# A change to a kernel

A Trainium2 kernel in raw Bass. Each change is traced through the code before it is run; then its result is given, and at the end why.

## The inputs

From the reference program:

~~~python
kernel_name = 'mk_audio_tower_d2_tok_audfeat512_r4_b7d00c'
~~~

The reference program's inputs, by name, type and shape:

~~~text
x: float32 [64, 256, 23]
L0_tok_W: float32 [128, 115]
L0_tok_b: float32 [128]
L0_tok_gamma: float32 [128]
L0_tok_beta: float32 [128]
L0_attn_W_proj: float32 [128, 128, 4]
L0_attn_W_filt: float32 [128, 128, 3]
L0_ffn_Wg: float32 [128, 8]
L0_ffn_W1: float32 [8, 128, 256]
L0_ffn_b1: float32 [8, 256]
L0_ffn_W2: float32 [8, 256, 128]
L0_ffn_b2: float32 [8, 128]
L1_attn_wq: float32 [128, 128]
L1_attn_bq: float32 [128]
L1_attn_wk: float32 [128, 128]
L1_attn_bk: float32 [128]
L1_attn_wv: float32 [128, 128]
L1_attn_bv: float32 [128]
L1_attn_wg: float32 [128, 128]
L1_attn_bg: float32 [128]
L1_ffn_Wg: float32 [128, 8]
L1_ffn_bg: float32 [8]
L1_ffn_W1: float32 [8, 128, 512]
L1_ffn_b1: float32 [8, 512]
L1_ffn_W2: float32 [8, 512, 128]
L1_ffn_b2: float32 [8, 128]
~~~

## The kernel

This version passes the check below. Parts that the changes do not touch are left out, as marked.

~~~python
from contextlib import ExitStack
import concourse.bass as bass
from concourse import mybir
FP32 = mybir.dt.float32
BF16 = mybir.dt.bfloat16
I32 = mybir.dt.int32
ALU = mybir.AluOpType
ACT = mybir.ActivationFunctionType
AX = mybir.AxisListType
B, T_IN, D_IN = 64, 256, 23
CTX = 5
L = T_IN - CTX + 1
HALF = L // 2
NT = 2 * B
TOK = B * L
F = 128
QT = 4
QN = QT * HALF
QF = QT * F
NQ = NT // QT
PATCH = CTX * D_IN
EPS = 1e-5
STAGES = 3
PAD = 3 * HALF
E = 8
TOPK = L * 2 // E
F0 = 256
F1 = 512
HEADS = 8
HD = F // HEADS
# ... lines 31 to 34 left out
RB = 256
# ... lines 36 to 44 left out
    def __init__(self, eng, sem, at=0, per=0, base=0):
        self.eng, self.sem, self.n, self.start = eng, sem, 0, at * per + base
# ... lines 47 to 51 left out
    def link(self, ins):
        self.sig(ins)
        self.wait()
class Tools:
    def __init__(self, nc, top):
        self.nc, self.top = nc, top
    def sem(self, name):
        return self.top.enter_context(self.nc.semaphore(name))
    def sb(self, ctx, name, shape, dt=FP32):
        return ctx.enter_context(self.nc.sbuf_tensor(name, list(shape), dt))
    def ps(self, ctx, name, dt=FP32):
        return ctx.enter_context(self.nc.psum_tensor(name, [128, 2048 // (4 if dt == FP32 else 2)], dt))
def tdnn(nc, k, d, ident, small, bn, fm, filt_dram):
    ctx = ExitStack()
    with ctx:
# ... lines 67 to 73 left out
        nhalf = k.sb(ctx, "nhalf", [F, 1])
# ... lines 75 to 80 left out
        consts = k.sem("consts")
# ... lines 82 to 96 left out
        def _(sp):
# ... lines 98 to 103 left out
            with sp.Fori(0, NQ // U) as i:
                for u in range(U):
                    sp.wait_ge(win_copied, i * U + u + 1)
                    for b in range(2):
                        at = d["x"][bass.ds((i * U + u) * (2 * T_IN * D_IN) + b * T_IN * D_IN, 1)]
                        src = bass.AP(at.tensor, at.offset, [[D_IN, HALF], [HALF * D_IN, 2], [1, PATCH]])
# ... lines 110 to 133 left out
        def _(act):
# ... lines 135 to 140 left out
            with act.Fori(0, NQ // U) as i:
# ... lines 142 to 144 left out
                for u in range(U):
                    act.wait_ge(y_done, i * U + u + 1)
                    apart(act)
                    act.activation(fm[:, bass.ds((i * U + u) * QN, QN)], p_y[u][:, 0:QN], ACT.Relu).then_inc(relu_done, 1)
        @block.gpsimd
        def _(pool):
            pool.memset(nhalf[:, :], -0.5).then_inc(nhalf_set, 1)
            pool.memset(filt[:, 0, :, 0:HALF], 0.0).then_inc(nhalf_set, 1)
            pool.memset(filt[:, 1, :, L:PAD], 0.0).then_inc(filt_zero, 1)
            pool.wait_ge(nhalf_set, 2)
            pool.wait_ge(bn_step, 2)
            pool.tensor_tensor(out=rs[:, 1:2], in0=rs[:, 0:1], in1=nhalf[:, :], op=ALU.pow).then_inc(rstd_done, 1)
        @block.vector
        def _(dve):
            for u in range(U):
                dve.memset(patch[:, u, :, PATCH:PATCH + 1], 1.0).then_inc(ones_set, 1)
            with dve.Fori(0, NQ) as i:
                dve.wait_ge(relu_done, i + 1 + U)
                dve.bn_stats(stats[:, bass.ds(i * 6, 6)], fm[:, bass.ds(i * QN, QN)]).then_inc(ones_set, 1)
# ... lines 164 to 167 left out
            dve.wait_ge(consts, 80)
# ... lines 169 to 172 left out
def first_norm(nc, k, d, ident, bn, fm, fm_rev, h0_dram):
    ctx = ExitStack()
    with ctx:
# ... lines 176 to 183 left out
        nhalf = k.sb(ctx, "nhalf_b", [HALF, QT])
# ... lines 185 to 195 left out
        xt_done = k.sem("xt_done")
# ... lines 197 to 200 left out
        def _(sp):
            with sp.Fori(0, NQ // U) as i:
                for u in range(U):
                    sp.wait_ge(ht_copied, i * U + u + 1 + U)
                    sp.dma_start(h0_dram[:, bass.ds((i * U + u) * QF, QF)], ht[:, u, :]).then_inc(h0_out[u], 16)
# ... lines 206 to 208 left out
        def _(pe):
            with pe.Fori(0, NQ // U) as i:
# ... lines 211 to 216 left out
                for u in range(U):
# ... lines 218 to 222 left out
                    m.then_inc(xt_done, 1)
        @block.scalar
        def _(act):
# ... lines 226 to 228 left out
            with act.Fori(0, NQ // U) as i:
                for u in range(U):
                    act.activation(hn[:, u, :], fm[:, bass.ds((i * U + u) * QN, QN)], ACT.Identity,
                                   bias=bn[:, 1:2], scale=bn[:, 0:1]).then_inc(hn_ready, 1)
# ... lines 233 to 236 left out
                for u in range(U):
                    act.wait_ge(xt_done, i * U + u + 1)
                    apart(act)
                    act.activation(fm[:, bass.ds((i * U + u) * QN, QN)], p_x[u][:, 0:QN], ACT.Copy).then_inc(fm_copied, 1)
        @block.gpsimd
        def _(pool):
            ch = Chain(pool, pool_step)
            ch.link(pool.memset(nhalf[:, :], -0.5))
            with pool.Fori(0, NQ // U) as i:
                for u in range(U):
# ... lines 247 to 250 left out
                    pool.tensor_tensor(out=lrs[:, u, :], in0=lve[:, u, :], in1=nhalf[:, :], op=ALU.pow).then_inc(rstd_done, 1)
        @block.vector
        def _(dve):
            dve.sem_inc(rev_copied, U)
            with dve.Fori(0, NQ // U) as i:
# ... lines 256 to 271 left out
                for u in range(U):
                    dve.wait_ge(fm_copied, i * U + u + 1)
                    rev = fm_rev[:, bass.ds((i * U + u) * QN, QN)].rearrange("p (j t) -> p j t", j=QT)
                    src = p_x[u][:, 0:QN].rearrange("p (j t) -> p j t", j=QT)[:, :, ::-1]
                    dve.tensor_copy(rev, src).then_inc(rev_copied, 1)
def convolutions(nc, k, d, fm, fm_rev, filt_dram, att_dram):
    ctx = ExitStack()
    with ctx:
# ... lines 280 to 284 left out
        NB = 8
# ... lines 286 to 305 left out
        def _(sp):
            sp.dma_start(w_proj[:, :, :, :], d["w_proj"]).then_inc(w_in, 16)
            with sp.Fori(0, NG) as g:
                for m in range(TILES):
                    s, c = m // (2 * NS), (m % (2 * NS)) * 2
                    kind, first = ((1, 0), (0, 1), (1, 0))[s]
                    at = filt_dram.ap().rearrange("r s c t -> (r s c t)")[
                        bass.ds(g * (CG * PAD) + ((kind * STAGES + s) * F + c) * PAD + first, 1)]
                    src = bass.AP(at.tensor, at.offset, [[1, HALF], [PAD, 2], [1, L]])
                    sp.wait_ge(conv_done, g * TILES + m + 1)
                    sp.dma_start(toep[:, m % TR, :, :], src).then_inc(toep_in[m % TR], 16)
        @block.tensor
        def _(pe):
            pe.wait_ge(w_in, 16)
            with pe.Fori(0, NG) as g:
                for n, (o, bg, half) in enumerate(banks()):
                    pe.wait_ge(proj_copied, g * BANKS + n + 1)
                    src = fm_rev if o else fm
# ... lines 324 to 349 left out
        def _(act):
            act.sem_inc(proj_copied, 4)
            with act.Fori(0, NG) as g:
                for n, (o, bg, half) in enumerate(banks()):
# ... lines 354 to 359 left out
                    src = p_p[n % 4][0:HALF, :].rearrange("t (b k) -> t k b", b=NB)
                    act.activation(dst, src, ACT.Copy).then_inc(proj_copied, 1)
# ... lines 362 to 371 left out
        def _(dve):
            dve.sem_inc(conv_done, TR)
            dve.sem_inc(prod_done, 4)
            with dve.Fori(0, NG) as g:
                for n in range(STEPS):
# ... lines 377 to 381 left out
                    if s < STAGES - 1:
                        dve.tensor_tensor(nxt, y, nxt, ALU.mult).then_inc(prod_done, 1)
# ... lines 384 to 389 left out
def attach_norm(nc, k, d, ident, h0_dram, att_dram, h, xf, s_tok):
    ctx = ExitStack()
    with ctx:
# ... lines 393 to 403 left out
        nhalf = k.sb(ctx, "nhalf_d", [HALF, QT])
        p_f = [k.ps(ctx, f"p_f{r}") for r in range(2)]
        p_x = [k.ps(ctx, f"p_xd{u}") for u in range(U)]
        p_l = [k.ps(ctx, f"p_l{r}") for r in range(2)]
        consts = k.sem("consts_d")
# ... lines 409 to 416 left out
        xt_done = k.sem("xt_done_d")
# ... lines 418 to 423 left out
        def _(sp):
            sp.dma_start(flip[:, :], d["flip"]).then_inc(consts, 16)
            sp.dma_start(wg0[:, :], d["wg0"]).then_inc(consts, 16)
            with sp.Fori(0, NQ // U) as i:
                for u in range(U):
                    sp.wait_ge(joined, i * U + u + 1)
                    sp.dma_start(h0[:, u, :], h0_dram[:, bass.ds((i * U + u) * QF, QF)]).then_inc(quad_in[u], 16)
# ... lines 431 to 434 left out
        def _(pe):
            pe.wait_ge(consts, 32)
            with pe.Fori(0, NQ // U) as i:
                for u in range(U):
# ... lines 439 to 441 left out
                    for j in range(QT):
                        b, half = j // 2, j % 2
# ... lines 444 to 446 left out
                for u in range(U):
# ... lines 448 to 453 left out
                    m.then_inc(xt_done, 1)
# ... lines 455 to 463 left out
        def _(act):
            act.sem_inc(xt_copied, U)
            with act.Fori(0, NQ // U) as i:
                for u in range(U):
# ... lines 468 to 470 left out
                    act.wait_ge(xt_done, n + 1)
                    act.activation(xt[:, u, :], p_x[u][:, 0:QN], ACT.Copy).then_inc(xt_copied, 1)
        @block.gpsimd
        def _(pool):
# ... lines 475 to 477 left out
            with pool.Fori(0, NQ // U) as i:
                pc = Chain(pool, pool_step, i, U, 1)
                for u in range(U):
# ... lines 481 to 483 left out
                    pool.tensor_tensor(out=lrs[:, u, :], in0=lve[:, u, :], in1=nhalf[:, :], op=ALU.pow).then_inc(rstd_done, 1)
                for u in range(U):
# ... lines 486 to 488 left out
                    pool.tensor_copy(xf[:, bass.ds(n * QN, QN)], xt[:, u, :]).then_inc(xf_copied, 1)
        @block.vector
        def _(dve):
            dve.sem_inc(joined, U)
            dve.sem_inc(log_copied, U)
            with dve.Fori(0, NQ // U) as i:
                ch = Chain(dve, dve_step, i, U)
                for u in range(U):
# ... lines 497 to 499 left out
                    dve.tensor_tensor(h[:, bass.ds(n * QF, QF)], p_f[u % 2][0:HALF, :], h0[:, u, :], ALU.add).then_inc(joined, 1)
# ... lines 501 to 517 left out
                for u in range(U):
# ... lines 519 to 521 left out
                    src = p_l[u % 2][0:HALF, 0:QT * E].rearrange("t (b h e) -> t h b e", b=2, h=2)
                    dve.tensor_copy(s_tok[:, :, bass.ds(n * 2, 2), :], src).then_inc(log_copied, 1)
def choose(nc, k, d, ident, h, s_tok, g_tok):
    ctx = ExitStack()
    with ctx:
        BG = 16
        NBG = B // BG
# ... lines 529 to 535 left out
        gate = k.sb(ctx, "gate", [128, NBG, L])
        ones = k.sb(ctx, "ones_e", [128, L])
# ... lines 538 to 540 left out
        p_s = [k.ps(ctx, f"p_s{r}") for r in range(2)]
        p_g = [k.ps(ctx, f"p_g{r}") for r in range(2)]
        p_b = [k.ps(ctx, f"p_b{r}") for r in range(4)]
# ... lines 544 to 546 left out
        probs = k.sem("probs")
# ... lines 548 to 570 left out
        def _(pe):
            pe.wait_ge(probs, 1)
# ... lines 573 to 587 left out
            for n in range(2 * NBG * 4):
                g, half, sub = n // 8, n // 4 % 2, n % 4
# ... lines 590 to 594 left out
        def _(dve):
            ch = Chain(dve, dve_step)
            ch.link(dve.tensor_reduce(mx[:, :], s_flat, AX.X, ALU.max))
            dve.tensor_tensor(s_flat, s_flat, mx[:, :].unsqueeze(2).to_broadcast([HALF, NT, E]), ALU.subtract).then_inc(shifted, 1)
# ... lines 599 to 601 left out
            dve.tensor_tensor(s_flat, s_flat, mx[:, :].unsqueeze(2).to_broadcast([HALF, NT, E]), ALU.mult).then_inc(probs, 1)
# ... lines 603 to 615 left out
            at = TOPK - 1 - 8 * (rounds - 1)
# ... lines 617 to 629 left out
            dve.tensor_tensor(gate[:, :, :], above[:, :, :], st[:, :, :], ALU.mult).then_inc(gates, NBG)
            for half in range(2):
                dve.wait_ge(g_t, half + 1)
                dve.tensor_copy(g_tok[:, half, :, :].rearrange("t b e -> t (b e)"), p_g[half][0:HALF, :])
            for n in range(2 * NBG * 4):
                g, half, sub = n // 8, n // 4 % 2, n % 4
                tiles = h[:, :].rearrange("t (b h f) -> t h b f", h=2, f=F)[:, half, g * BG + sub * 4:g * BG + sub * 4 + 4, :]
                dve.wait_ge(b2_done, n + 1)
                dve.tensor_tensor(tiles, p_b[n % 4][0:HALF, :].rearrange("t (b f) -> t b f", b=4), tiles, ALU.add).then_inc(b2_added, 1)
            dve.wait_ge(b2_added, 2 * NBG * 4)
def mixture0(nc, k, d, h, xf, g_tok):
    ctx = ExitStack()
    with ctx:
# ... lines 643 to 685 left out
        def _(act):
            act.sem_inc(gelu_done, 4)
            act.wait_ge(w_in, 48)
            with act.Fori(0, NQ) as i:
                for e in range(E):
                    n = i * E + e
                    act.wait_ge(w2_done, n + 1)
                    for c in range(CH):
                        act.wait_ge(w1_done, n * 2 + c + 1)
                        act.activation(hid[:, e % 4, c, :], p_1[e % 2][c][:, 0:QN], ACT.Gelu,
                                       bias=b1[:, e, c:c + 1]).then_inc(gelu_done, 1)
        @block.vector
        def _(dve):
            dve.sem_inc(w2_done, 4)
            dve.sem_inc(acc_done, 4)
            with dve.Fori(0, NQ) as i:
# ... lines 702 to 705 left out
                for e in range(E):
# ... lines 707 to 710 left out
                    for j in range(QT):
                        at = bass.ds(i * QF + j * F, F)
                        a = acc[:, j * F:(j + 1) * F]
                        m = dve.scalar_tensor_tensor(h[:, at] if e == E - 1 else a, p_2[e % 4][0:HALF, j * F:(j + 1) * F],
                                                     gq[:, j % 2, j // 2, e:e + 1], h[:, at] if e == 0 else a,
                                                     ALU.mult, ALU.add)
                    m.then_inc(acc_done, 1)
# ... lines 718 to 735 stand in the diff
                    k.sb(ctx, "lve_" + name, [HALF, 2, QT]), k.sb(ctx, "lrs_" + name, [HALF, 2, QT]))
        prep_norm = norm_buffers("p")
# ... lines 738 to 749 stand in the diff
        xrt = k.sb(ctx, "xrt", [F, QN])
        xs = k.sb(ctx, "xs", [HALF, 2, QF])
        lg = k.sb(ctx, "lg", [HALF, QT, E])
# ... lines 753 to 759 left out
        p_b = k.ps(ctx, "p_bq")
        p_s = [k.ps(ctx, f"p_sc{r}") for r in range(2)]
        p_o = [k.ps(ctx, f"p_o{u}") for u in range(2)]
        p_r = k.ps(ctx, "p_r")
        p_l = k.ps(ctx, "p_lr")
        consts = k.sem("consts_g")
        set_up = k.sem("set_up")
        prep_step = k.sem("prep_step")
        route_step = k.sem("route_step")
        pool_prep = k.sem("pool_prep")
        pool_route = k.sem("pool_route")
        var_p = k.sem("var_p")
        var_r = k.sem("var_r")
        rstd_p = k.sem("rstd_p")
        rstd_r = k.sem("rstd_r")
        xn_ready = k.sem("xn_ready_g")
        xt_done = k.sem("xt_done_g")
        xt_copied = k.sem("xt_copied_g")
        q_done = k.sem("q_done")
        q_copied = k.sem("q_copied")
        k_done = k.sem("k_done")
        k_copied = k.sem("k_copied")
        vg_done = k.sem("vg_done")
        v_added = k.sem("v_added")
        silu_done = k.sem("silu_done")
        s_done = k.sem("s_done")
        decayed = k.sem("decayed")
        av_done = k.sem("av_done")
        h3_done = k.sem("h3_done")
        h3_out = [k.sem(f"h3_out{u}") for u in range(2)]
        xr_ready = k.sem("xr_ready")
        xr_done = k.sem("xr_done")
        xr_copied = k.sem("xr_copied")
        lg_done = k.sem("lg_done")
# ... lines 794 to 796 left out
        pre_done = k.sem("pre_done")
        idx_done = k.sem("idx_done")
# ... lines 799 to 811 stand in the diff
                sp.wait_ge(h3_done, q + 1 + 2)
                dst = h3_dram[bass.ds(q * QN, QN), :].rearrange("(j t) f -> t j f", j=QT)
# ... lines 814 to 817 left out
            for u in range(2):
                sp.wait_ge(h3_out[u], 16 * (NQ // 2 + 1))
# ... lines 820 to 826 stand in the diff
                for j in range(QT):
                    m = pe.transpose(p_a[:, j * HALF:(j + 1) * HALF], xn[:, u, j * F:(j + 1) * F], ident[0:HALF, 0:HALF])
                m.then_inc(xt_done, 1)
            def prep_q(q, u):
                pe.wait_ge(xt_copied, q + 1)
                pe.matmul(p_b[:, 0:QN], wq[:, :], xt[:, u, :], start=True, stop=True).then_inc(q_done, 1)
# ... lines 833 to 839 stand in the diff
                    for half in range(2):
                        j = 2 * b + half
                        m = pe.matmul((p_b, p_a)[b][0:HALF, half * 2 * F:(half + 1) * 2 * F],
                                      xt[:, u, j * HALF:(j + 1) * HALF], wvg[:, :], start=True, stop=True)
# ... lines 844 to 872 stand in the diff
                for j in range(QT):
                    m = pe.transpose(p_r[:, j * HALF:(j + 1) * HALF], xr[:, u, j * F:(j + 1) * F], ident[0:HALF, 0:HALF])
                m.then_inc(xr_done, 1)
            def route_logits(q):
# ... lines 877 to 889 stand in the diff
                        m = pe.matmul(to, ones[:, :], hot[:, i, :], start=(j == QT and i == 0), stop=(i == j - 1))
                m.then_inc(pre_done, 1)
            def quad(q, u, prep, route):
                for n in range(NH):
                    scores(q, u, n)
# ... lines 895 to 916 stand in the diff
            prep_v(0, 0)
            quad(0, 0, True, False)
# ... lines 919 to 926 left out
            route_places(NQ - 1)
        @block.scalar
        def _(act):
# ... lines 930 to 951 stand in the diff
                act.activation(xrt[:, :], p_r[:, 0:QN], ACT.Copy).then_inc(xr_copied, 1)
            def route_exp(q):
                act.wait_ge(z_ready, q + 1)
                act.activation(ez[:, :, :], lg[:, :, :], ACT.Exp).then_inc(ez_done, 1)
# ... lines 956 to 971 stand in the diff
            with act.Fori(1, NQ // 2 - 1) as t:
                quad(t * 2, 0, True, True)
                quad(t * 2 + 1, 1, True, True)
            quad(NQ - 2, 0, True, True)
            quad(NQ - 1, 1, False, True)
            route_x(NQ - 1)
# ... lines 978 to 985 stand in the diff
                apart(pool)
                ch = Chain(pool, step, q, 1)
                ch.link(pool.tensor_scalar(lve[:, u, :], lmv[:, u, :, 1], EPS, None, ALU.add))
                pool.tensor_tensor(out=lrs[:, u, :], in0=lve[:, u, :], in1=nhalf[:, :], op=ALU.pow).then_inc(done, 1)
            def send(q, u, t):
                if not (isinstance(q, int) and q == 0):
                    pool.wait_ge(sent[1 - u], (t + u) * 64)
                    pool.sem_inc(xs_free, 1)
                pool.wait_ge(idx_done, q + 2)
                apart(pool)
                for j in range(QT):
# ... lines 997 to 1006 stand in the diff
            quad(0, 0, 0, True, False)
            quad(1, 1, 0, True, True)
# ... lines 1009 to 1013 left out
            rstd(NQ - 1, 1, var_r, route_norm, pool_route, rstd_r)
            send(NQ - 1, 1, NQ // 2 - 1)
            for u in range(2):
# ... lines 1017 to 1028 stand in the diff
                lst, lmv, _, _ = bufs
                for j in range(QT):
                    m = dve.bn_stats(lst[:, u, j, :], src(j))
# ... lines 1032 to 1036 left out
            def normed(u, bufs, src, to):
                _, lmv, _, lrs = bufs
                for j in range(QT):
                    m = dve.tensor_scalar(to[:, u, j * F:(j + 1) * F], src(j), lmv[:, u, j, 0:1], lrs[:, u, j:j + 1],
                                          ALU.subtract, ALU.mult)
                return m
            def prep_stats(q, u):
                stats(Chain(dve, prep_step, q, 1), u, prep_norm, lambda j: h[:, bass.ds(q * QF + j * F, F)], var_p)
            def prep_xn(q, u):
                dve.wait_ge(xt_done, q + 1)
                dve.wait_ge(rstd_p, q + 1)
                apart(dve)
# ... lines 1049 to 1070 stand in the diff
                dve.wait_ge(xr_done, q + 1)
                dve.wait_ge(rstd_r, q + 1)
                normed(u, route_norm, lambda j: h3[:, u, j * F:(j + 1) * F], xr).then_inc(xr_ready, 1)
            def over_e(r):
                return r4[:, r, :].unsqueeze(2).to_broadcast([HALF, QT, E])
            def over_j(c):
# ... lines 1077 to 1083 stand in the diff
                dve.wait_ge(ez_done, q + 1)
                dve.tensor_reduce(r4[:, 1, :], ez[:, :, :], AX.X, ALU.add)
                ch.link(dve.tensor_reduce(r4[:, 2, :], ez[:, :, :], AX.X, ALU.max))
                dve.reciprocal(r4[:, 3, :], r4[:, 1, :])
                ch.link(dve.tensor_tensor(eq[:, :, :], ez[:, :, :], over_e(2), ALU.is_equal))
                dve.tensor_tensor(r4[:, 4, :], r4[:, 2, :], r4[:, 3, :], ALU.mult)
# ... lines 1090 to 1101 stand in the diff
                ch.link(dve.tensor_reduce(r4[:, 0, :], pz[:, :, :], AX.X, ALU.add))
                dve.tensor_copy(idx[:, u, :], r4[:, 0, :]).then_inc(idx_done, 1)
            ROUTE_LINKS = 11
# ... lines 1105 to 1125 stand in the diff
            prep_stats(0, 0)
            prep_xn(0, 0)
            prep_vg(0, 0)
# ... lines 1129 to 1131 left out
                quad(t * 2, 0, t, True, True)
                quad(t * 2 + 1, 1, t, True, True)
            quad(NQ - 2, 0, NQ // 2 - 1, True, True)
# ... lines 1135 to 1143 stand in the diff
    with ctx:
        zeros = k.sb(ctx, "zeros", [128, RB // 128 * F])
# ... lines 1146 to 1152 left out
        consts = k.sem("consts_h")
# ... lines 1154 to 1159 left out
        def _(pool):
            pool.memset(zeros[:, :], 0.0).then_inc(zero_set, 1)
        def rows(ap):
            return ap.rearrange("(p r) f -> p (r f)", p=128)
        @block.sync
        def _(sp):
            sp.dma_start(kk[:, :, :], d["kk"]).then_inc(consts, 16)
            sp.dma_start(v[:, 8, :], d["region"]).then_inc(consts, 16)
            sp.dma_start(v[:, 9, :], d["number"]).then_inc(consts, 16)
            sp.wait_ge(zero_set, 1)
            sp.dma_start(rows(h3_dram[TOK:TOK + RB, :]), zeros[:, :]).then_inc(zero_out, 16)
            sp.dma_start(rows(xs_dram[DUMMY_IN:DUMMY_IN + RB, :]), zeros[:, :]).then_inc(zero_out, 16)
            sp.wait_ge(ends_ready, 1)
            for e in range(E):
                row = sp.value_load(vi[0:1, 0, e:e + 1], min_val=e * REG, max_val=e * REG + TOK)
                sp.dma_start(rows(xs_dram[bass.ds(row, RB), :]), zeros[:, :]).then_inc(zero_out, 16)
            sp.wait_ge(zero_out, 16 * (E + 2))
        @block.vector
        def _(dve):
            ch = Chain(dve, step)
            count, tiles, off, first, ones, last, region, number = (v[:, r, :] for r in (0, 1, 2, 3, 4, 5, 8, 9))
            ch.link(dve.memset(ones, 1.0))
            dve.wait_ge(consts, 48)
# ... lines 1183 to 1208 left out
def mixture1(nc, k, d, ident, tab, xs_dram, h3_dram, out):
    ctx = ExitStack()
    with ctx:
# ... lines 1212 to 1291 left out
        def _(pe):
# ... lines 1293 to 1299 left out
            def first(t, u):
# ... lines 1301 to 1337 left out
        def _(act):
# ... lines 1339 to 1342 left out
            with act.Fori(0, NK // 2) as i:
                for u in range(2):
                    t = i * 2 + u
                    act.wait_ge(y_done, t + 1)
                    for c in range(CH):
                        if c % 2 == 0:
                            act.wait_ge(up_done, t * 2 + c // 2 + 1 + 4)
                        m = act.activation(hid[:, u, c, :], p_u[u][c // 2][:, c % 2 * RB:(c % 2 + 1) * RB], ACT.Relu,
                                           bias=b1e[:, u, c:c + 1])
# ... lines 1352 to 1354 left out
        def _(dve):
# ... lines 1356 to 1362 left out
            def result(t, r4, turn):
# ... lines 1364 to 1373 left out
                dve.tensor_tensor(res[:, r4, :, :], y[:, u, :, :], h3[:, r4, :, :], ALU.add).then_inc(res_done, 1)
# ... lines 1375 to 1388 left out
def audio_tower(nc, d, out):
    top = ExitStack()
    with top:
# ... lines 1392 to 1394 left out
        filt_dram = nc.dram_tensor("filt_dram", [2, STAGES, F, PAD], FP32)
        ident = k.sb(top, "ident", [128, 128])
        small = k.sb(top, "small", [128, 8])
# ... lines 1398 to 1418 left out
        retain_and_route(nc, k, d, ident, small, h, base, xs_dram, h3_dram)
        plan_tiles(nc, k, d, base, tab, xs_dram, h3_dram)
        mixture1(nc, k, d, ident, tab, xs_dram, h3_dram, out)
def constants():
    import numpy as np
    half = F // 2
    freqs = np.float32(10000.0) ** (-np.arange(half, dtype=np.float32) / np.float32(half))
# ... lines 1426 to 1436 stand in the diff
            "number": np.arange(E, dtype=np.float32)[None, :],
            "kk": np.repeat(np.arange(NK, dtype=np.float32), E).reshape(1, NK, E)}
    return {**more, "ident": np.eye(128, dtype=np.float32), "flip": np.eye(HALF, dtype=np.float32)[::-1].copy(), "pe_t": np.ascontiguousarray(pe.T)}
def kernel(**inputs):
    import numpy as np
    import concourse.bacc as bacc
    from concourse.bass_utils import run_bass_kernel_spmd
    a = {n: np.asarray(v) for n, v in inputs.items()}
    rows = constants()
    rows["x"] = a["x"].reshape(-1)
    rows["tok_w"] = np.concatenate([a["L0_tok_W"].T, a["L0_tok_b"][None, :]], axis=0)
    even = rows.pop("even")
    rows["small"] = np.stack([a["L0_tok_gamma"], a["L0_tok_beta"], even, (even == 0).astype(np.float32), a["L1_attn_bq"],
# ... lines 1450 to 1467 left out
    rows = {n: np.ascontiguousarray(v) for n, v in rows.items()}
# ... lines 1469 to 1475 left out
~~~

## The check

Each version is built for the chip and then run in the instruction-level simulator with its race detector on. The run must end, and the outputs must be finite and agree with the reference within bounds. A version can fail by a data race, a semaphore race, a deadlock, NaN or inf, wrong values, a read of memory that it has not written, or a refusal by the build. The simulator fills memory that was never written with NaN and refuses most reads of bytes that still belong to an earlier tile. The race detector takes semaphore waits and drains, with what follows from them, as order. Queue order serves between TensorE's matmuls and transposes, except in the row-tile case below; on another engine it does not order a compute instruction's write after an earlier compute instruction's read, whatever the distance. It also counts as data races, when nothing orders them, two engines on one PSUM bank and 32-partition quadrant, reads included; two matmuls from different row tiles of one tiling mode into one bank and quadrant; and two Pool instructions in which different Q7 cores both read or both write the same 16 partitions, the cores being counted from each operand's start partition. A wait on an engine's compute instruction covers its earlier compute instructions. Most reads of SBUF or PSUM bytes last written under another tensor's name are refused, padding included.

## Change 1, to the kernel above

~~~diff
--- before.py
+++ after.py
@@ -718,18 +718,21 @@
 def retain_and_route(nc, k, d, ident, small, h, base, xs_dram, h3_dram):
     ctx = ExitStack()
     with ctx:
-        W = 3 * HALF
+        HG = 4
+        STEP = [(b, jt, it, g) for b in range(2) for jt, it in ((0, 0), (1, 0), (1, 1)) for g in range(HEADS // HG)]
+        NH = len(STEP)
+        WL = 96
         wq = k.sb(ctx, "wq", [F, F])
         wk = k.sb(ctx, "wk", [F, F])
         wvg = k.sb(ctx, "wvg", [F, 2 * F])
         bvg = k.sb(ctx, "bvg", [HALF, 2 * F])
-        wg1 = k.sb(ctx, "wg1", [F, E])
+        wg1 = k.sb(ctx, "wg1", [F, WL])
         bg1 = k.sb(ctx, "bg1", [HALF, E])
         prio = k.sb(ctx, "prio", [HALF, E])
         before_f = k.sb(ctx, "before_f", [HALF, HALF])
         before = k.sb(ctx, "before", [HALF, HALF], BF16)
         ones = k.sb(ctx, "ones_g", [HALF, HALF], BF16)
-        decay = k.sb(ctx, "decay", [HALF, HEADS, W])
+        decay = k.sb(ctx, "decay", [HALF, 2, HEADS, HALF])
         nhalf = k.sb(ctx, "nhalf_g", [HALF, QT])
         def norm_buffers(name):
             return (k.sb(ctx, "lst_" + name, [HALF, 2, QT, 6]), k.sb(ctx, "lmv_" + name, [HALF, 2, QT, 2]),
@@ -738,12 +741,12 @@
         route_norm = norm_buffers("r")
         xn = k.sb(ctx, "xn_g", [HALF, 2, QF])
         xt = k.sb(ctx, "xt_g", [F, 2, QN])
-        q_even = k.sb(ctx, "q_even", [F, 2, QN])
-        q_odd = k.sb(ctx, "q_odd", [F, 2, QN])
+        qm = k.sb(ctx, "qm", [F, 2, HEADS, QN])
         kt = k.sb(ctx, "kt", [F, 2, QN])
-        vg = k.sb(ctx, "vg", [HALF, 2, QT, 2 * F])
+        vp = k.sb(ctx, "vp", [HALF, 2, QT, HEADS, F])
+        gate = k.sb(ctx, "gate_g", [HALF, QF])
         silu = k.sb(ctx, "silu", [HALF, 2, QF])
-        probs = k.sb(ctx, "probs_g", [HALF, 4, W])
+        probs = k.sb(ctx, "probs_g", [HALF, 4, QN])
         gated = k.sb(ctx, "gated", [HALF, QF])
         h3 = k.sb(ctx, "h3", [HALF, 2, QF])
         xr = k.sb(ctx, "xr", [HALF, 2, QF])
@@ -799,13 +802,13 @@
         sent = [k.sem(f"sent{u}") for u in range(2)]
         xs_free = k.sem("xs_free")
         block = ctx.enter_context(nc.Block())
-        NH = 2 * HEADS
-        HEAD = [2 * (n % 4) + n // 4 % 2 for n in range(NH)]
         @block.sync
         def _(sp):
-            for name, to in (("wq", wq), ("wk", wk), ("wvg", wvg), ("wg1", wg1), ("before", before_f)):
+            for name, to in (("wq", wq), ("wk", wk), ("wvg", wvg), ("before", before_f)):
                 sp.dma_start(to[:, :], d[name]).then_inc(consts, 16)
-            sp.dma_start(decay[:, :, :], d["decay"]).then_inc(consts, 16)
+            sp.dma_start(decay[:, :, :, :], d["decay"]).then_inc(consts, 16)
+            sp.wait_ge(set_up, 1)
+            sp.dma_start(wg1[:, 0:E], d["wg1"]).then_inc(consts, 16)
             for name, to, n in (("bvg", bvg, 2 * F), ("bg1", bg1, E), ("prio", prio, E), ("region", base, E)):
                 sp.dma_start(to[:, :], bass.AP(d[name].tensor, 0, [[0, HALF], [1, n]])).then_inc(consts, 16)
             def store(q, u):
@@ -820,7 +823,7 @@
         @block.tensor
         def _(pe):
             pe.wait_ge(consts, 160)
-            pe.wait_ge(set_up, 3)
+            pe.wait_ge(set_up, 6)
             def prep_x(q, u):
                 pe.wait_ge(xn_ready, q + 1)
                 pe.wait_ge(v_added, q * 2 + 2)
@@ -833,7 +836,7 @@
             def prep_k(q, u):
                 pe.matmul(p_a[:, 0:QN], wk[:, :], xt[:, u, :], start=True, stop=True).then_inc(k_done, 1)
             def prep_v(q, u):
-                pe.wait_ge(q_copied, q * 2 + 2)
+                pe.wait_ge(q_copied, q + 1)
                 for b in range(2):
                     if b:
                         pe.wait_ge(k_copied, q + 1)
@@ -844,29 +847,27 @@
                     m.then_inc(vg_done, 1)
             def scores(q, u, n):
                 if n == 0:
-                    pe.wait_ge(q_copied, q * 2 + 2)
+                    pe.wait_ge(q_copied, q + 1)
                     pe.wait_ge(k_copied, q + 1)
                 pe.wait_ge(decayed, q * NH + n + 1)
-                b, head = n // HEADS, HEAD[n]
-                rows = slice(head // 2 * 32, head // 2 * 32 + 32)
-                qq = (q_even, q_odd)[head % 2]
-                at = b * L
-                pe.matmul(p_s[n % 2][0:HALF, 0:HALF], kt[rows, u, at:at + HALF], qq[rows, u, at:at + HALF],
-                          start=True, stop=True)
-                pe.matmul(p_s[n % 2][0:HALF, HALF:W], kt[rows, u, at + HALF:at + L], qq[rows, u, at:at + L],
+                b, jt, it, g = STEP[n]
+                pe.matmul(p_s[n % 2][0:HALF, 0:QN], kt[:, u, (2 * b + jt) * HALF:(2 * b + jt + 1) * HALF],
+                          qm[:, u, g * HG:(g + 1) * HG, (2 * b + it) * HALF:(2 * b + it + 1) * HALF],
                           start=True, stop=True).then_inc(s_done, 1)
             def values(q, u, n):
                 if n == 0:
                     pe.wait_ge(h3_done, q + 1)
                     pe.wait_ge(v_added, q * 2 + 2 + 2)
                 pe.wait_ge(decayed, q * NH + n + 1 + 2)
-                b, head = n // HEADS, HEAD[n]
-                pr = probs[:, n % 4, :]
-                hd = slice(head * HD, (head + 1) * HD)
-                to = [p_o[u][0:HALF, (2 * b + half) * F + head * HD:(2 * b + half) * F + (head + 1) * HD] for half in range(2)]
-                pe.matmul(to[0], pr[:, 0:HALF], vg[:, u, 2 * b, hd], start=True, stop=False)
-                pe.matmul(to[0], pr[:, HALF:2 * HALF], vg[:, u, 2 * b + 1, hd], start=False, stop=True)
-                pe.matmul(to[1], pr[:, 2 * HALF:W], vg[:, u, 2 * b + 1, hd], start=True, stop=True).then_inc(av_done, 1)
+                b, jt, it, g = STEP[n]
+                first, last = jt == it and g == 0, jt == 1 and g == HEADS // HG - 1
+                flat = vp[:, u, 2 * b + jt, :, :].rearrange("t h x -> t (h x)")
+                for c in range(HG):
+                    head = g * HG + c
+                    at = head * (F - HD)
+                    m = pe.matmul(p_o[u][0:HALF, (2 * b + it) * F:(2 * b + it + 1) * F], probs[:, n % 4, c * HALF:(c + 1) * HALF],
+                                  flat[:, at:at + F], start=(first and c == 0), stop=(last and c == HG - 1))
+                m.then_inc(av_done, 1)
             def route_x(q, u):
                 pe.wait_ge(xr_ready, q + 1)
                 pe.wait_ge(xr_copied, q + 1)
@@ -877,13 +878,13 @@
                 pe.wait_ge(xr_copied, q + 2)
                 pe.wait_ge(idx_done, q + 1)
                 for j in range(QT):
-                    m = pe.matmul(p_l[0:HALF, j * E:(j + 1) * E], xrt[:, j * HALF:(j + 1) * HALF], wg1[:, :],
+                    m = pe.matmul(p_l[0:HALF, j * WL:(j + 1) * WL], xrt[:, j * HALF:(j + 1) * HALF], wg1[:, :],
                                   start=True, stop=True)
                 m.then_inc(lg_done, 1)
             def route_places(q):
                 pe.wait_ge(hot_ready, q + 1)
                 for j in range(QT + 1):
-                    to = p_l[0:HALF, (QT + j) * E:(QT + j + 1) * E]
+                    to = p_l[0:HALF, QT * WL + j * E:QT * WL + (j + 1) * E]
                     if j < QT:
                         m = pe.matmul(to, before[:, :], hot[:, j, :], start=True, stop=(j == 0))
                     for i in range(j):
@@ -895,22 +896,22 @@
                     if n:
                         values(q, u, n - 1)
                     if prep:
+                        if n == 3:
+                            prep_x(q + 1, 1 - u)
                         if n == 5:
-                            prep_x(q + 1, 1 - u)
-                        if n == 8:
                             prep_q(q + 1, 1 - u)
+                        if n == 6:
+                            prep_k(q + 1, 1 - u)
                         if n == 9:
-                            prep_k(q + 1, 1 - u)
-                        if n == 12:
                             prep_v(q + 1, 1 - u)
                     if route:
                         if n == 6:
                             route_x(q - 1, 1 - u)
-                        if n == 10:
+                        if n == 8:
                             route_logits(q - 1)
+                        if n == 11:
+                            route_places(q - 1)
                 values(q, u, NH - 1)
-                if route:
-                    route_places(q - 1)
             prep_x(0, 0)
             prep_q(0, 0)
             prep_k(0, 0)
@@ -930,22 +931,27 @@
             act.sem_inc(xr_copied, 1)
             for u in range(2):
                 act.sem_inc(h3_out[u], 16)
-            act.wait_ge(set_up, 3)
+            act.wait_ge(set_up, 6)
             def prep_x(q, u):
                 act.wait_ge(vg_done, q * 2 + 2)
                 act.wait_ge(xt_done, q + 1 + 2)
                 act.activation(xt[:, u, :], p_a[:, 0:QN], ACT.Copy).then_inc(xt_copied, 1)
-            def prep_qk(q, u):
+            def prep_q(q, u):
                 act.wait_ge(s_done, q * NH + NH)
                 act.wait_ge(q_done, q + 1)
-                act.activation(q_even[:, u, :], p_b[:, 0:QN], ACT.Identity, bias=small[:, 6:7], scale=small[:, 2:3]).then_inc(q_copied, 1)
-                act.activation(q_odd[:, u, :], p_b[:, 0:QN], ACT.Identity, bias=small[:, 7:8], scale=small[:, 3:4]).then_inc(q_copied, 1)
+                for head in range(HEADS):
+                    rows, odd = slice(head // 2 * 32, head // 2 * 32 + 32), head % 2
+                    m = act.activation(qm[rows, u, head, :], p_b[rows, 0:QN], ACT.Identity, bias=small[rows, 6 + odd:7 + odd],
+                                       scale=small[rows, 2 + odd:3 + odd])
+                m.then_inc(q_copied, 1)
+            def prep_k(q, u):
+                act.wait_ge(s_done, q * NH + NH)
                 act.wait_ge(k_done, q + 1)
                 act.activation(kt[:, u, :], p_a[:, 0:QN], ACT.Identity, bias=small[:, 5:6]).then_inc(k_copied, 1)
             def prep_silu(q, u):
                 act.wait_ge(h3_done, q + 1)
                 act.wait_ge(v_added, q * 2 + 2 + 2)
-                act.activation(silu[:, u, :].rearrange("t (j f) -> t j f", j=QT), vg[:, u, :, F:2 * F], ACT.Silu).then_inc(silu_done, 1)
+                act.activation(silu[:, u, :], gate[:, :], ACT.Silu).then_inc(silu_done, 1)
             def route_x(q):
                 act.wait_ge(lg_done, q + 1)
                 act.wait_ge(xr_done, q + 1 + 2)
@@ -956,16 +962,18 @@
             def quad(q, u, prep, route):
                 if prep:
                     prep_x(q + 1, 1 - u)
+                    prep_q(q + 1, 1 - u)
                 if route:
                     route_x(q - 1)
                 if prep:
-                    prep_qk(q + 1, 1 - u)
+                    prep_k(q + 1, 1 - u)
                 if route:
                     route_exp(q - 1)
                 if prep:
                     prep_silu(q + 1, 1 - u)
             prep_x(0, 0)
-            prep_qk(0, 0)
+            prep_q(0, 0)
+            prep_k(0, 0)
             prep_silu(0, 0)
             quad(0, 0, True, False)
             quad(1, 1, True, True)
@@ -978,8 +986,9 @@
             route_exp(NQ - 1)
         @block.gpsimd
         def _(pool):
-            pool.memset(nhalf[:, :], -0.5).then_inc(set_up, 1)
-            pool.wait_ge(set_up, 3)
+            pool.memset(nhalf[:, :], -0.5)
+            pool.memset(vp[:, :, :, :, :], 0.0).then_inc(set_up, 1)
+            pool.wait_ge(set_up, 6)
             def rstd(q, u, var, bufs, step, done):
                 _, lmv, lve, lrs = bufs
                 pool.wait_ge(var, q + 1)
@@ -997,10 +1006,10 @@
                     pool.indirect_dma_start(xs_dram[:, :], bass.IndirectOffsetOnAxis(ap=idx[:, u, j:j + 1], axis=0),
                                             xs[:, u, j * F:(j + 1) * F], None).then_inc(sent[u], 16)
             def quad(q, u, t, prep, route):
+                if prep:
+                    rstd(q + 1, 1 - u, var_p, prep_norm, pool_prep, rstd_p)
                 if route:
                     rstd(q - 1, 1 - u, var_r, route_norm, pool_route, rstd_r)
-                if prep:
-                    rstd(q + 1, 1 - u, var_p, prep_norm, pool_prep, rstd_p)
                 if route:
                     send(q - 1, 1 - u, t - 1 if u == 0 else t)
             rstd(0, 0, var_p, prep_norm, pool_prep, rstd_p)
@@ -1017,12 +1026,14 @@
                 pool.wait_ge(sent[u], 64 * (NQ // 2))
         @block.vector
         def _(dve):
-            for s, n in ((xt_done, 2), (vg_done, 4), (v_added, 2), (s_done, 32), (decayed, 2), (av_done, 32),
-                         (h3_done, 2), (xr_done, 2), (lg_done, 1), (idx_done, 1), (xs_free, 2)):
+            for s, n in ((xt_done, 2), (vg_done, 4), (v_added, 2), (s_done, 2 * NH), (decayed, 2), (av_done, 2 * NH),
+                         (h3_done, 2), (xr_done, 2), (lg_done, 1), (silu_done, 1), (idx_done, 1), (xs_free, 2)):
                 dve.sem_inc(s, n)
+            dve.memset(wg1[:, :], 0.0).then_inc(set_up, 1)
+            dve.memset(qm[:, :, :, :], 0.0).then_inc(set_up, 1)
             dve.wait_ge(consts, 160)
             dve.tensor_copy(before[:, :], before_f[:, :])
-            dve.memset(ones[:, :], 1.0)
+            dve.memset(ones[:, :], 1.0).then_inc(set_up, 1)
             dve.tensor_tensor(small[:, 6:7], small[:, 4:5], small[:, 2:3], ALU.mult).then_inc(set_up, 1)
             dve.tensor_tensor(small[:, 7:8], small[:, 4:5], small[:, 3:4], ALU.mult).then_inc(set_up, 1)
             def stats(ch, u, bufs, src, var):
@@ -1049,22 +1060,29 @@
                 normed(u, prep_norm, lambda j: h[:, bass.ds(q * QF + j * F, F)], xn).then_inc(xn_ready, 1)
             def prep_vg(q, u):
                 dve.wait_ge(av_done, q * NH + NH)
+                dve.wait_ge(silu_done, q + 1)
                 for b in range(2):
                     dve.wait_ge(vg_done, q * 2 + b + 1 + 4)
                     src = (p_b, p_a)[b][0:HALF, :].rearrange("t (j n) -> t j n", j=2)
-                    dve.tensor_tensor(vg[:, u, 2 * b:2 * b + 2, :], src,
-                                      bvg[:, :].unsqueeze(1).to_broadcast([HALF, 2, 2 * F]), ALU.add).then_inc(v_added, 1)
+                    for half in range(2):
+                        dve.tensor_tensor(vp[:, u, 2 * b + half, :, 0:HD], src[:, half, 0:F].rearrange("t (h x) -> t h x", h=HEADS),
+                                          bvg[:, 0:F].rearrange("t (h x) -> t h x", h=HEADS), ALU.add)
+                    dve.tensor_tensor(gate[:, b * 2 * F:(b + 1) * 2 * F].rearrange("t (j f) -> t j f", j=2), src[:, :, F:2 * F],
+                                      bvg[:, F:2 * F].unsqueeze(1).to_broadcast([HALF, 2, F]), ALU.add).then_inc(v_added, 1)
             def decaying(q, n):
-                dve.wait_ge(av_done, q * NH + n + 29)
-                dve.wait_ge(s_done, q * NH + n + 1 + 32)
-                dve.tensor_tensor(probs[:, n % 4, :], p_s[n % 2][0:HALF, 0:W], decay[:, HEAD[n], :], ALU.mult).then_inc(decayed, 1)
+                _, jt, it, g = STEP[n]
+                dve.wait_ge(av_done, q * NH + n - 3 + 2 * NH)
+                dve.wait_ge(s_done, q * NH + n + 1 + 2 * NH)
+                dve.tensor_tensor(probs[:, n % 4, :], p_s[n % 2][0:HALF, 0:QN],
+                                  decay[:, jt - it, g * HG:(g + 1) * HG, :].rearrange("t h x -> t (h x)"), ALU.mult).then_inc(decayed, 1)
             def finish(ch, q, u, t):
-                dve.wait_ge(av_done, q * NH + NH + 32)
-                dve.wait_ge(silu_done, q + 1)
+                dve.wait_ge(av_done, q * NH + NH + 2 * NH)
+                dve.wait_ge(silu_done, q + 1 + 1)
                 ch.link(dve.tensor_tensor(gated[:, :], p_o[u][0:HALF, :], silu[:, u, :], ALU.mult))
                 dve.wait_ge(h3_out[u], t * 16 + 16)
                 apart(dve)
                 dve.tensor_tensor(h3[:, u, :], gated[:, :], h[:, bass.ds(q * QF, QF)], ALU.add).then_inc(h3_done, 1)
+            def route_stats(ch, q, u):
                 dve.wait_ge(h3_done, q + 1 + 2)
                 stats(ch, u, route_norm, lambda j: h3[:, u, j * F:(j + 1) * F], var_r)
             def route_xn(q, u):
@@ -1077,7 +1095,7 @@
                 return c[:, :].unsqueeze(1).to_broadcast([HALF, QT, E])
             def logits(ch, q):
                 dve.wait_ge(lg_done, q + 1 + 1)
-                ch.link(dve.tensor_tensor(lg[:, :, :], p_l[0:HALF, 0:QT * E].rearrange("t (j e) -> t j e", j=QT), over_j(bg1), ALU.add))
+                ch.link(dve.tensor_tensor(lg[:, :, :], p_l[0:HALF, 0:QT * WL].rearrange("t (j e) -> t j e", j=QT)[:, :, 0:E], over_j(bg1), ALU.add))
                 ch.link(dve.tensor_reduce(r4[:, 0, :], lg[:, :, :], AX.X, ALU.max))
                 dve.tensor_tensor(lg[:, :, :], lg[:, :, :], over_e(0), ALU.subtract).then_inc(z_ready, 1)
             def choice(ch, q, u):
@@ -1090,12 +1108,13 @@
                 ch.link(dve.tensor_tensor(eq[:, :, :], eq[:, :, :], over_j(prio), ALU.mult))
                 ch.link(dve.tensor_reduce(r4[:, 5, :], eq[:, :, :], AX.X, ALU.max))
                 dve.tensor_tensor(hot[:, :, :], eq[:, :, :], over_e(5), ALU.is_equal).then_inc(hot_ready, 1)
+            def rows(q, u):
                 dve.wait_ge(xs_free, q + 1)
                 dve.tensor_tensor(xs[:, u, :].rearrange("t (j f) -> t j f", j=QT), xr[:, u, :].rearrange("t (j f) -> t j f", j=QT),
                                   r4[:, 4, :].unsqueeze(2).to_broadcast([HALF, QT, F]), ALU.mult)
             def places(ch, q, u):
                 dve.wait_ge(pre_done, q + 1)
-                pl = p_l[0:HALF, QT * E:(2 * QT + 1) * E]
+                pl = p_l[0:HALF, QT * WL:QT * WL + (QT + 1) * E]
                 ch.link(dve.tensor_tensor(pz[:, :, :], pl[:, 0:QT * E].rearrange("t (j e) -> t j e", j=QT), over_j(base), ALU.add))
                 dve.tensor_tensor(base[:, :], pl[:, QT * E:(QT + 1) * E], base[:, :], ALU.add)
                 ch.link(dve.tensor_tensor(pz[:, :, :], pz[:, :, :], hot[:, :, :], ALU.mult))
@@ -1105,21 +1124,27 @@
             def quad(q, u, t, prep, route):
                 if route:
                     ch = Chain(dve, route_step, q - 1, ROUTE_LINKS)
-                    finish(ch, q - 1, 1 - u, t - 1 if u == 0 else t)
-                if prep:
-                    prep_stats(q + 1, 1 - u)
                 for n in range(NH):
                     decaying(q, n)
-                    if prep and n == 2:
-                        prep_xn(q + 1, 1 - u)
-                    if route and n == 2:
-                        route_xn(q - 1, 1 - u)
-                    if route and n == 10:
-                        logits(ch, q - 1)
-                    if route and n == 12:
-                        choice(ch, q - 1, 1 - u)
-                    if prep and n == 13:
-                        prep_vg(q + 1, 1 - u)
+                    if prep:
+                        if n == 0:
+                            prep_stats(q + 1, 1 - u)
+                        if n == 2:
+                            prep_xn(q + 1, 1 - u)
+                        if n == 10:
+                            prep_vg(q + 1, 1 - u)
+                    if route:
+                        if n == 1:
+                            finish(ch, q - 1, 1 - u, t - 1 if u == 0 else t)
+                        if n == 3:
+                            route_stats(ch, q - 1, 1 - u)
+                        if n == 5:
+                            route_xn(q - 1, 1 - u)
+                        if n == 8:
+                            logits(ch, q - 1)
+                        if n == 9:
+                            choice(ch, q - 1, 1 - u)
+                            rows(q - 1, 1 - u)
                 if route:
                     places(ch, q - 1, 1 - u)
                     assert ch.n == ROUTE_LINKS
@@ -1135,9 +1160,11 @@
             quad(NQ - 1, 1, NQ // 2 - 1, False, True)
             ch = Chain(dve, route_step, NQ - 1, ROUTE_LINKS)
             finish(ch, NQ - 1, 1, NQ // 2 - 1)
+            route_stats(ch, NQ - 1, 1)
             route_xn(NQ - 1, 1)
             logits(ch, NQ - 1)
             choice(ch, NQ - 1, 1)
+            rows(NQ - 1, 1)
             places(ch, NQ - 1, 1)
 def plan_tiles(nc, k, d, base, tab, xs_dram, h3_dram):
     ctx = ExitStack()
@@ -1426,11 +1453,8 @@
     phi = np.arange(L, dtype=np.float32)[:, None] * freqs.astype(np.float32)[None, :]
     pe = np.concatenate([np.sin(phi), np.cos(phi)], axis=-1).astype(np.float32)
     gamma = 1.0 - 2.0 ** (-5.0 - np.arange(HEADS, dtype=np.float64))
-    decay = np.zeros((HALF, HEADS, 3 * HALF), np.float32)
-    for first, j0, width in ((0, 0, HALF), (HALF, HALF, L)):
-        rel = (np.arange(HALF)[:, None] + j0) - np.arange(width)[None, :]
-        for n in range(HEADS):
-            decay[:, n, first:first + width] = np.where(rel >= 0, gamma[n] ** np.maximum(rel, 0), 0.0) / np.sqrt(HD)
+    rel = np.arange(HALF)[:, None, None, None] - np.arange(HALF) + HALF * np.arange(2)[:, None, None]
+    decay = (np.where(rel >= 0, gamma[:, None] ** np.maximum(rel, 0), 0.0) / np.sqrt(HD)).astype(np.float32)
     even = (np.arange(F) // HD % 2 == 0).astype(np.float32)
     more = {"decay": decay, "even": even, "before": np.triu(np.ones((HALF, HALF), np.float32), 1),
             "prio": (E - np.arange(E, dtype=np.float32))[None, :], "region": (REG * np.arange(E, dtype=np.float32))[None, :],
~~~

### Trace

1. Hunks in order.
 - Constants and buffers: `STEP` (12 tuples, so `NH` = 12) and `WL` = 96. `wg1`, `decay`, `qm`, `vp`, `gate_g` and `probs` get new shapes; `q_even`, `q_odd` and `vg` go.
 - SP: `wg1` now loads after `sp.wait_ge(set_up, 1)`.
 - PE: waits `set_up` 6 and `q_copied` `q + 1`; scores cover four heads at full K; values accumulate over heads into `p_o`; logits sit at stride 96 in `p_l`; the schedule moves.
 - ACT: `prep_q` does eight row-sliced copies, `prep_k` is split off, and silu reads `gate`.
 - Pool: memsets `vp`; the `rstd` order is swapped.
 - DVE: new memsets and seeds; `prep_vg`, `decaying`, `finish`, `route_stats` and `rows` are reshaped.
 - Host: `decay` is recomputed.

2. Constants. `HALF` = 126, `QN` = 504, `QF` = 512, `NQ` = 32. `scores` writes `p_s[..][0:HALF, 0:QN]`, 504 fp32 = 2016 bytes, within one 2 KiB bank. `p_l` ends at 384 + 40 = 424 columns, also within a bank. The moving operand `qm[:, u, g*4:(g+1)*4, 126 columns]` has 504 columns, within 512.

3. Do zero-padded heads put values in the right columns? Head `h` holds data at 128h..128h+15 of `flat`, and the slice starts at 112h, so the data sits at offset 16h. The previous head's data ends at 16h - 112, at most 0 for h = 7; the next head's begins at 128 + 16h. Only one head's data lies in each slice, and Pool's memset supplies the zeros.

4. Does `start` in `values` clear a live group? For b = 0 the order is (0,0) g0, g1; (1,0) g0, g1; (1,1) g0, g1. Output it = 0 has `first` at jt = 0, g0 and `last` at jt = 1, g1. Output it = 1 then starts at jt = 1, g0 and ends at g1. The four groups in `p_o[u]` run one after another. The Trainium skill's PSUM page says a start clears bits over the bank but leaves data, so finished groups survive.

5. Is the decay mapping right? `decay[:, jt - it]` has index 0 on diagonals and 1 for jt = 1, it = 0. The host's `rel` is key - query + 126 * index. Probabilities are [key t, query] and `rel >= 0` matches the former orientation, key + 126 against query 0..125. Shape [126, 2, 8, 126] matches the buffer.

6. Ring counts. `decaying` waits `av_done` at q*12 + n - 3 + 24, with a seed of 24. At q = 0, n = 4 it needs 25, so `values` 0 is finished before slot 0 is reused. `decayed` is seeded with 2; score 2 needs 3, hence step 0's multiply, and values 0 need 3. These agree.

7. New waits around `gate`. `silu_done` is seeded with 1; `prep_vg(0)` needs 1, `prep_vg(1)` needs 2, after silu 0 read `gate`. `finish(0)` needs 2, also after silu 0. `v_added` is incremented on the `gate` write, and the skill's engine order plus the check's rule that a wait covers earlier instructions takes in the two `vp` writes.

8. Ring for `qm`. `prep_q(q+1, 1-u)` waits `s_done` at (q+1)*12 + 12 against a seed of 24, hence scores through quad q - 1, the last reader of that half. PE issues `prep_q` at n = 5, long after. PE's `scores` waits `q_copied` `q + 1`, one increment per quad on the last of eight activations. No hole appears.

9. `p_l` after the moves. `route_logits` for q - 1 waits `idx_done`, so places of q - 2 are read. `route_places` at n = 11 waits `hot_ready`, which follows the DVE read of the logits. DVE reaches `choice` at n = 9, after `decaying(q, 9)`, which needs PE's score 9 only. PE at n = 11 therefore gets its wait satisfied.

10. `set_up` increments: Pool 1 (after `vp`), DVE `wg1` 1, `qm` 1, `ones` 1, `small` 2. The total is 6, so the waits on 6 are complete. But `sp.wait_ge(set_up, 1)` is meant for DVE's `dve.memset(wg1[:, :], 0.0).then_inc(set_up, 1)`. Pool's `pool.memset(vp[:, :, :, :, :], 0.0).then_inc(set_up, 1)` can equally supply that 1. Nothing orders Pool's increment after DVE's, so the `wg1` load would not be ordered after the memset. That is a semaphore race in any built version.

11. Space: growth is large. Per partition, `qm` is counted at 64512 against 8064 for the two old tensors; `vp` is 2*4*8*128*4 = 32768 against 8192. `gate` adds 2048, `probs` 2016 and `wg1` 352; `decay` gives back 4032. Net on these counts: 56448 + 24576 + 2048 + 2016 + 352 - 4032 = 81408 bytes.

12. Total in this phase.
 - Weights and constants: 512 + 512 + 1024 + 1024 + 384 + 32 + 32 + 504 + 252 + 252 + 8064 + 16 = 12608.
 - Norm buffers: 2*320 = 640.
 - Working, with `qm` counted as in step 11: `xn` 4096, `xt` 4032, `qm` 64512, `kt` 4032, `vp` 32768, `gate` 2048, `silu` 4096, `probs` 8064, `gated` 2048, `h3` 4096, `xr` 4096, `xrt` 2016, `xs` 4096, `lg` 128, together 140128.
 - `h` is indexed to column 32*512 = 16384; at `k.sb`'s default FP32 that is 65536. Its declaration is left out.
 - Sum on these counts: 12608 + 640 + 140128 + 65536 = 218912, before `ident` (512) and the unseen small routing tensors.

13. The limit. The skill's SBUF page gives 224 KiB active and about 208 KiB usable, once the 16 KiB descriptor scratch is reserved. The kernel issues `pool.indirect_dma_start`, which is software-generated and uses those rings. On this count 218912 exceeds that by about 6,000 bytes, before the remaining tensors. Without the scratch deduction (229376) it would fit, and a narrower `h` would also fit; neither is suggested by the printed lines. Before the change the same sum is 137504, so the passing version fits.

14. Weighing. Two faults stand: the allocation total is above the usable partition, met while building; and the ambiguous `set_up` wait would be reported at run time. The first comes earlier, provided `h` is fp32. The forecast is that the build refuses the kernel for lack of SBUF space, with the semaphore race on `set_up` as the next candidate.

Verdict before the run: the build refuses it (chance of passing: 4 in 100).

### Result

The version failed with a semaphore race.

~~~text
SemaphoreRace: SP (I-3545) waits for semaphore $178 set_up >= 1, which can be met by Pool (I-4648) (incremented it to 1) and also by DVE (I-4837) (incremented it to 2), DVE (I-4838) (incremented it to 3): on hardware the wait may pass after either.
~~~

## Trying a fix

Step 10 found it: SP I-3545 is the `wg1` wait, Pool I-4648 the `vp` memset, DVE I-4837 and I-4838 the `wg1` and `qm` memsets. The load needs a semaphore that only the `wg1` memset raises; `set_up` then totals 5.

~~~diff
--- before.py
+++ after.py
@@ -768,4 +768,5 @@
         consts = k.sem("consts_g")
         set_up = k.sem("set_up")
+        wg1_zero = k.sem("wg1_zero")
         prep_step = k.sem("prep_step")
         route_step = k.sem("route_step")
@@ -808,5 +809,5 @@
                 sp.dma_start(to[:, :], d[name]).then_inc(consts, 16)
             sp.dma_start(decay[:, :, :, :], d["decay"]).then_inc(consts, 16)
-            sp.wait_ge(set_up, 1)
+            sp.wait_ge(wg1_zero, 1)
             sp.dma_start(wg1[:, 0:E], d["wg1"]).then_inc(consts, 16)
             for name, to, n in (("bvg", bvg, 2 * F), ("bg1", bg1, E), ("prio", prio, E), ("region", base, E)):
@@ -824,5 +825,5 @@
         def _(pe):
             pe.wait_ge(consts, 160)
-            pe.wait_ge(set_up, 6)
+            pe.wait_ge(set_up, 5)
             def prep_x(q, u):
                 pe.wait_ge(xn_ready, q + 1)
@@ -932,5 +933,5 @@
             for u in range(2):
                 act.sem_inc(h3_out[u], 16)
-            act.wait_ge(set_up, 6)
+            act.wait_ge(set_up, 5)
             def prep_x(q, u):
                 act.wait_ge(vg_done, q * 2 + 2)
@@ -989,5 +990,5 @@
             pool.memset(nhalf[:, :], -0.5)
             pool.memset(vp[:, :, :, :, :], 0.0).then_inc(set_up, 1)
-            pool.wait_ge(set_up, 6)
+            pool.wait_ge(set_up, 5)
             def rstd(q, u, var, bufs, step, done):
                 _, lmv, lve, lrs = bufs
@@ -1030,5 +1031,5 @@
                          (h3_done, 2), (xr_done, 2), (lg_done, 1), (silu_done, 1), (idx_done, 1), (xs_free, 2)):
                 dve.sem_inc(s, n)
-            dve.memset(wg1[:, :], 0.0).then_inc(set_up, 1)
+            dve.memset(wg1[:, :], 0.0).then_inc(wg1_zero, 1)
             dve.memset(qm[:, :, :, :], 0.0).then_inc(set_up, 1)
             dve.wait_ge(consts, 160)
~~~

`wg1_zero` has one increment, so its wait names the `wg1` memset alone. The waits for 5 on `set_up` need all five remaining increments: Pool's one and DVE's four. DVE raises `wg1_zero` before its own wait for 160 on `consts`, so no cycle forms. One more semaphore is taken, and no SBUF. The remaining risk is a second fault in the moved schedule; a recount of its rings and waits shows none. Chance of passing: 82 in 100.

The patched version passed the check.

The run confirms that a semaphore raised by the `wg1` memset alone, with the other setup waits at 5, passes the check; the patched version was not run on a chip. The patch cures the fault and adds no order beyond the memset before the load. It gives up one semaphore and no part of the change. No run tested the new wait and the lowered totals apart.

## Why change 1 failed

The deciding rule is the message's: a wait may not be satisfiable by different increments, unless those that it did not count are ordered after the wait or after the ones that it counted. The waits on 6 need every increment, so they are unambiguous.

A chip could be harmed: the Trainium skill's overview says engines synchronize only through semaphores. If Pool's increment came first, DVE's zeros could land after the loaded weights and wipe columns `0:E`, giving wrong logits (not run).

Before the change `wg1` was loaded whole with no memset, and every printed wait on `set_up` needed all 3.

The trace in hindsight. Step 10 found this race correctly: Pool is the rival, since the `qm` increment comes behind the `wg1` one on DVE. Step 9 says that `decaying(q, 9)` needs score 9 only; it also waits on `av_done` for values through step 5, which PE issues at n = 6, so that step's conclusion stands. Steps 13 and 14 went wrong by placing a space refusal before it.

The total of step 12 does not recount to 218912: step 11 counted `qm` at 64512, but 2*8*504*4 is 32256, so the net growth is 49152, the working buffers come to 107872 and the sum to 186656; step 13 made the wrong total a refusal, and also took two premises unchecked: that `h`, whose declaration is not printed, is fp32, and that the builder deducts the 16 KiB scratch, taken from the SBUF page's "about 208 KiB usable". With both premises granted, 186656 is still within about 208 KiB. The message comes from a version that built, and the patched version keeps the same tensors and passes, so the named space fault is in neither. Neither premise had to fail: the doubled `qm` alone made the excess.

The printed code already decided the matter in step 10: increments from two engines that nothing orders and a wait for 1, against a total resting on a doubled product and an unprinted declaration.

To carry over. When a change adds a wait for fewer than all the increments of a shared semaphore, or adds an increment beside such a wait, list every increment that could meet it. One that is ordered after the wait, or after the increments that the wait counts, is safe; if engines that nothing orders both qualify, the wait identifies none of them. Recount each product of a space total before ranking a refusal for space above that.
